# A change to a kernel

A Trainium2 kernel in raw Bass. Each change is traced through the code before it is run; then its result is given, and at the end why.

## The inputs

The reference program's inputs, by name, type and shape:

~~~text
x: float32 [4, 512, 256]
ctx_1024: float32 [4, 1024, 256]
mask_1x1xSxS2_ik0: int32 [1, 1, 512, 1024]
L0_attn_w_qkv: float32 [256, 3072]
L0_attn_w_o: float32 [1024, 256]
L0_attn_log_p: float32 [16, 1, 1]
L0_attn_log_a: float32 [16, 1, 1]
L0_attn_w1: float32 [32, 32]
L0_attn_b1: float32 [32]
L0_attn_w2: float32 [32, 16]
L0_attn_b2: float32 [16]
L0_xattn_Wq: float32 [256, 256]
L0_xattn_Wk: float32 [256, 256]
L0_xattn_Wv: float32 [256, 256]
L0_xattn_Wo: float32 [256, 256]
L0_xattn_bo: float32 [256]
L0_ffn_Wq: float32 [256, 512]
L0_ffn_Wk: float32 [256, 512]
L0_ffn_Ws: float32 [256, 40]
L0_ffn_Wd: float32 [256, 40]
L0_ffn_Wv: float32 [5, 256, 64]
L0_ffn_Wo: float32 [5, 64, 256]
L1_attn_W_qkv: float32 [768, 256]
L1_attn_W_o: float32 [256, 256]
L1_xattn_w_q: float32 [256, 256]
L1_xattn_b_q: float32 [256]
L1_xattn_w_k: float32 [256, 256]
L1_xattn_b_k: float32 [256]
L1_xattn_w_v: float32 [256, 256]
L1_xattn_b_v: float32 [256]
L1_xattn_w_o: float32 [256, 256]
L1_xattn_b_o: float32 [256]
L1_ffn_gate_w: float32 [32, 256]
L1_ffn_gate_bias: float32 [32]
L1_ffn_w_gate: float32 [32, 128, 256]
L1_ffn_w_up: float32 [32, 128, 256]
L1_ffn_w_down: float32 [32, 256, 128]
L1_ffn_sh_gate: float32 [256, 256]
L1_ffn_sh_up: float32 [256, 256]
L1_ffn_sh_down: float32 [256, 256]
~~~

## The kernel

This version passes the check below. Parts that the changes do not touch are left out, as marked.

~~~python
import itertools
import numpy as np
import concourse.bass as bass
from concourse import mybir
from contextlib import ExitStack
F32 = mybir.dt.float32
BF16 = mybir.dt.bfloat16
I32 = mybir.dt.int32
ALU = mybir.AluOpType
ACT = mybir.ActivationFunctionType
AX = mybir.AxisListType
P = 128
# ... lines 13 to 16 left out
BANK = 512
# ... lines 18 to 26 left out
def rope_pair_tables():
# ... lines 28 to 33 left out
    dims = [d for _, width in HEAD_GROUPS for d in range(HD) for _ in range(width)]
# ... lines 35 to 38 left out
    def link(self, ins):
        self.n += 1
        ins.then_inc(self.sem, 1)
        self.eng.wait_ge(self.sem, self.n)
# ... lines 43 to 65 left out
class Attn16:
    def __init__(self, name, nk, causal, masked, rope, cross):
        self.name, self.nk, self.causal, self.masked, self.rope, self.cross = name, nk, causal, masked, rope, cross
        self.nj = nk // P
        self.halves = nk // BANK
        if cross:
            self.tiles = [("k", t, f) for t in range(2) for f in range(self.halves)] + [("q", 0, 0), ("q", 1, 0)]
            self.split_order = [0, 1, 4, 2, 3, 5]
# ... lines 74 to 80 stand in the diff
        if causal:
            self.s_tiles = [(i, 0, (i + 1) * P) for i in range(NI)]
            self.units = [[j] for j in range(self.nj)]
        else:
            self.s_tiles = [(i, f * BANK, BANK) for i in range(NI) for f in range(self.halves)]
            self.units = [[2 * u, 2 * u + 1] for u in range(self.nj // 2)]
        self.half = self.nj // 2
        self.steps = 4 * self.nj + self.half
        self.ns = len(self.s_tiles)
        self.slots, self.slots_to = self.slot_order()
        self.tile_slot = {x[1:]: k for k, x in enumerate(self.slots) if x[0] == "s"}
        self.den_slot = {x[1]: k for k, x in enumerate(self.slots) if x[0] == "den"}
# ... lines 93 to 98 stand in the diff
            out.append((2 * (t // self.nj), t % self.nj))
        if t >= self.half:
            out.append((2 * ((t - self.half) // self.nj) + 1, (t - self.half) % self.nj))
        return out
    def first_step(self, m):
        return m * self.half
    def turn(self, t):
        return sum(len(self.pairs_at(x)) for x in range(t))
    def slot_order(self):
        ns, lead = self.ns, 4
        rate = 2 * ns // self.half
# ... lines 110 to 112 left out
        for t in range(self.steps + 3):
            g, r = divmod(t - self.half - self.nj - 1, self.nj)
# ... lines 115 to 118 left out
            g, r = divmod(t - self.half - self.nj - 2, self.nj)
# ... lines 120 to 123 left out
    def rows_after(self, t):
        def ready(t):
            return sum(self.tile_slot[h, self.ns - 1] < self.slots_to[t] for h in range(NH)) if t >= 0 else 0
        return range(ready(t - 1) if t > 0 else 0, ready(t))
# ... lines 128 to 134 stand in the diff
CE = Attn16("E", CTX, False, True, False, True)
CFG = {"B": CB, "D": CD, "E": CE}
QPART = [0, 0, 0, 1, 1, 2]
KPART = [0, 1, 2, 0, 1, 0]
STACKED = 16 * (len(QPART) + len(KPART))
HEAD_GROUPS = [(0, 2), (2, 2), (4, 4)]
GROUP_AT = {8 * t + first: 3 * t + gr for t in range(2) for gr, (first, _) in enumerate(HEAD_GROUPS)}
# ... lines 142 to 148 left out
EARLY = {"A": [3, 2, 1], "B": [0, 1], "C": [0, 1, 2], "D": [0, 1], "E": [0, 1]}
def decoder(nc, io, out, rounds=B):
    ctx = ExitStack()
    with ctx:
# ... lines 153 to 163 left out
        ident = sb("ident", [P, P])
# ... lines 165 to 172 left out
        half = sb("half", [P, NI])
# ... lines 174 to 184 left out
        bkE = sb("bkE", [P, 2])
# ... lines 186 to 193 left out
        w1A = sb("w1A", [P, 2, 64])
# ... lines 195 to 200 left out
        ps = ctx.enter_context(nc.psum_tensor("ps", [P, 8, BANK], F32))
# ... lines 202 to 220 left out
        next_xn = sem("next_xn")
        next_tr = sem("next_tr")
        next_T = sem("next_T")
        w_loaded = {s: sem(f"w_loaded_{s}") for s in "BCDE"}
# ... lines 225 to 231 stand in the diff
            with ExitStack() as inner:
                return fn(lambda name, shape, dt=F32: inner.enter_context(nc.sbuf_tensor(name, shape, dt)))
        NVAL = 4
        def attn16_mem(sb2):
# ... lines 236 to 245 left out
            m.update(scope(lambda sb3: dict(QP=sb3("QP", [P, 3, 2, S], BF16), KP=sb3("KP", [P, 3, 2, CTX], BF16),
                                            val=sb3("val", [P, NVAL, BANK]), rope=sb3("rope", [P, BANK]), rest=sb3("rest", [P, BANK]))))
# ... lines 248 to 250 left out
            m["PT"] = sb2("PT", [P, 2, 2, 2, BANK])
# ... lines 252 to 255 left out
        slot_of = {s: n % 2 for n, s in enumerate(ORDER)}
        def W(stage, first, cols):
            return wbuf[:, slot_of[stage], first:first + cols]
        def ln_stats(ch, rows, var, early=()):
            for i in set(range(NI)) - set(early):
                last = nc.vector.bn_stats(out=st6[:, i, :], in_=rows(i))
# ... lines 262 to 266 left out
        def ln_scaled(dve, ch, rows, powered, n, done):
# ... lines 268 to 271 left out
            for i in range(NI):
                nc.vector.tensor_scalar(xn[:, i, :], rows(i), mv[:, i, 0:1], rstd[:, i:i + 1],
                                        ALU.subtract, ALU.mult).then_inc(done, 1)
        def add_residual(stage, i, start):
            nc.tensor.matmul(y_tile(ps, stage, i), ident[:, :], x[:, i, :], start=start, stop=False, skip_group_check=(stage != "C"))
        def ln_dve(dve, ch, n, before):
            if before == "A":
# ... lines 279 to 281 left out
            rows = lambda i: y_tile(ps, before, i)
            ln_stats(ch, rows, ln_var, EARLY[before])
            ln_scaled(dve, ch, rows, ln_pow, n, ln_xn)
# ... lines 285 to 290 left out
        def ln_pool(pool, n):
            pool.wait_ge(ln_var, n + 1)
            nc.gpsimd.tensor_tensor(rstd[:, :], mv[:, :, 1], half[:, :], ALU.pow).then_inc(ln_pow, 1)
        xnTA = wbuf[:, 0, 2560:2560 + KD * S].rearrange("p (k c) -> p k c", k=KD)
        def next_pool(pool):
            pool.wait_ge(next_var, 1)
            nc.gpsimd.tensor_tensor(rstd[:, :], mv[:, :, 1], half[:, :], ALU.pow).then_inc(next_pow, 1)
        def next_pe(pe, k, bank):
# ... lines 299 to 302 left out
        def next_act(act, k, bank):
            act.wait_ge(next_tr, k + 1)
            nc.scalar.activation(xnTA[:, k, :], ps[:, bank, :], ACT.Copy).then_inc(next_T, 1)
        def keep_warm(count, bank=7):
            for _ in range(count):
                nc.tensor.matmul(ps[:, bank, :], identb[:, :], mneg[:, 0, 0:BANK], start=True, stop=True)
# ... lines 309 to 319 left out
        def a16_sp(sp, c):
            m = M16
            g = lambda n: sm[c.name, n]
            sp.dma_start(m["KS"][KR:KST, :, :].rearrange("p h n -> p (h n)").bitcast(mybir.dt.uint16), io["k_unit"].partition_broadcast(3)).then_inc(g("k_ones"), 16)
            for kind, t, gr in c.moves:
                n = S if kind == "q" else c.nk
                stack, parts, order = (m["QS"], m["QP"], QPART) if kind == "q" else (m["KS"], m["KP"], KPART)
                last = max(k for k, e in enumerate(c.split_order) if c.tiles[e][:2] == (kind, t))
                sp.wait_ge(g("split"), last + 1)
                first, width = HEAD_GROUPS[gr]
                for r, a in enumerate(order):
                    sp.dma_start(stack[HD * r:HD * (r + 1), 8 * t + first:8 * t + first + width, 0:n],
                                 parts[HD * first:HD * (first + width), a, t, 0:n]).then_inc(g(f"stack_in{3 * t + gr}"), 16)
        def a16_pool(pool, ch, c):
            vp = M16["VP"][:, 0:c.nj, :, :].rearrange("p j h d -> p (j h) d")
            ch.link(nc.gpsimd.memset(vp[:, :, HD:32], 0.0))
            nc.gpsimd.memset(vp[:, :, HD:HD + 1], 1.0).then_inc(sm[c.name, "v_zero"], 1)
        def a16_pe(pe, c, n):
            m = M16
            g = lambda s: sm[c.name, s]
            src = ctxT if c.cross else xnT
# ... lines 341 to 347 left out
            def project(e):
                kind, t, f = c.tiles[e]
                if e >= c.banks_deep:
                    pe.wait_ge(g("val"), e - c.banks_deep + 1)
# ... lines 352 to 359 left out
                last.then_inc(g("proj"), 1)
            def values(j):
                if j >= 2:
                    pe.wait_ge(g("v_up"), j - 1)
                for e in range(2):
                    jt = 2 * j + e
                    o = ps[:, 6 + j % 2, e * DM:(e + 1) * DM]
                    for k in range(KD):
                        last = nc.tensor.matmul(o, src[:, k, jt * P:(jt + 1) * P],
                                                W(c.name, wv + k * DM, DM), start=(k == 0), stop=(k == KD - 1 and not c.masked))
                    if c.masked:
                        last = nc.tensor.matmul(o, ones[:, :], bvE[0:1, :], start=False, stop=True)
                last.then_inc(g("v_mm"), 1)
# ... lines 373 to 392 left out
            pe.wait_ge(g("v_up"), c.nj // 2)
            pe.wait_ge(g("val"), len(c.tiles))
            keep_warm(WARM_STACK)
            plain = not (c.causal or c.masked)
            def scores(k):
                _, h, e = c.slots[k]
                if h in GROUP_AT and e == 0:
                    pe.wait_ge(g(f"stack_in{GROUP_AT[h]}"), STACKED)
# ... lines 401 to 406 left out
                last.then_inc(g("slot_mm"), 1)
            def den_turned(k):
# ... lines 409 to 413 left out
                last.then_inc(g("slot_mm"), 1)
            def inverse_spread(k):
# ... lines 416 to 420 left out
                last.then_inc(g("slot_mm"), 1)
            def fill(first, end):
                for k in range(first, end):
                    if k >= 2:
                        pe.wait_ge(g("slot_free"), k - 1)
# ... lines 426 to 439 left out
            def scores_t(t, x):
                k = c.turn(t) + x
                mp, j = c.pairs_at(t)[x]
                if k == 0:
                    pe.wait_ge(g("k_ones"), 16)
# ... lines 445 to 448 left out
                q0 = j * P if c.causal else 0
                for e in range(2):
                    o = ps[:, 2 + 2 * (k % 2) + e, 0:S - q0]
                    h = 2 * mp + e
                    last = nc.tensor.matmul(o, m["KS"][0:KST, h, j * P:(j + 1) * P], m["QS"][0:KST, h, q0:S],
# ... lines 454 to 456 left out
                    if c.masked:
                        last = nc.tensor.matmul(o, identb[:, :], mnegT[:, j, :], start=False, stop=True)
                last.then_inc(g("st_mm"), 1)
            def weighted(t):
                pe.wait_ge(g("exp"), c.turn(t + 1))
                for mp, j in c.pairs_at(t):
                    if j == 0 and mp >= 2:
                        pe.wait_ge(g("o_up"), mp - 1)
                    q0 = j * P if c.causal else 0
                    for e in range(2):
                        h = 2 * mp + e
                        r = 32 * (h % 4)
                        last = nc.tensor.matmul(ps[r:r + 32, 6, q0:S], m["VP"][:, j, h, :], m["PT"][:, mp % 2, j % 2, e, 0:S - q0],
# ... lines 470 to 498 left out
            pe.wait_ge(g("slot_free"), c.norm_slot[2] + 1)
# ... lines 500 to 509 left out
            pe.wait_ge(g("slot_free"), c.norm_slot[3] + 1)
# ... lines 511 to 513 left out
        def a16_act(act, c, n):
            m = M16
            g = lambda s: sm[c.name, s]
            def val(e):
                kind, t, f = c.tiles[e]
                act.wait_ge(g("proj"), e + 1)
# ... lines 520 to 525 stand in the diff
                    nc.scalar.activation(o, ps[:, c.bank(e), :], ACT.Copy).then_inc(g("val"), 1)
            def values(j):
                act.wait_ge(g("v_mm"), j + 1)
                nc.scalar.activation(m["VP"][:, 2 * j:2 * j + 2, :, 0:HD],
                                     ps[:, 6 + j % 2, :].rearrange("p (j h d) -> p j h d", j=2, d=HD), ACT.Copy).then_inc(g("v_up"), 1)
            if c.cross:
                for e in range(4):
                    val(e)
            ln_act(act, n)
            act.wait_ge(g("v_zero"), 1)
            values(0)
            if c.cross:
                for e in (4, 5):
                    val(e)
            for j in range(1, c.nj // 2):
                values(j)
            def row(h):
                act.wait_ge(g("m_mm"), h + 1)
                nc.scalar.activation(m["QS"][KR:KST, h, :], ps[KR:KST, 7, :], ACT.Copy).then_inc(g("m_row"), 1)
            def exponent(t, x):
                k = c.turn(t) + x
# ... lines 547 to 554 left out
            def gather(t):
                for mp, j in c.pairs_at(t):
                    if j == c.nj - 1:
                        act.wait_ge(g("pv"), t + 1)
                        if mp == 0:
                            for gr in GROUP_AT.values():
                                act.wait_ge(g(f"stack_in{gr}"), STACKED)
                        r = 64 * (mp % 2)
                        nc.scalar.activation(m["OT"][r:r + 64, mp // 2, :], ps[r:r + 64, 6, :], ACT.Copy).then_inc(g("o_up"), 1)
            for h in c.rows_after(0):
                row(h)
            for t in range(c.steps):
                exponent(t, 0)
                if t:
                    for h in c.rows_after(t):
                        row(h)
                if len(c.pairs_at(t)) == 2:
                    exponent(t, 1)
                if t:
                    gather(t - 1)
            gather(c.steps - 1)
# ... lines 576 to 583 stand in the diff
            for k, e in enumerate(c.split_order):
                kind, t, f = c.tiles[e]
                if c.rope:
                    dve.wait_ge(g("proj"), e + 1)
                    b0 = c.bank(e)
                    if e >= 1:
                        dve.wait_ge(g("split"), e)
                    ch.link(nc.vector.tensor_tensor(m["rope"][:, :], ps[:, b0 + 1, :], sinD[:, :], ALU.mult))
                    ch.link(nc.vector.tensor_tensor(m["val"][:, e % NVAL, :], ps[:, b0, :], cosD[:, :], ALU.mult))
                    nc.vector.tensor_tensor(m["val"][:, e % NVAL, :], m["val"][:, e % NVAL, :], m["rope"][:, :], ALU.add).then_inc(g("val"), 1)
                dve.wait_ge(g("val"), e + 1)
                if c.masked and kind == "q":
                    ch.link(nc.vector.tensor_tensor(m["val"][:, e % NVAL, :], m["val"][:, e % NVAL, :], live[:, :], ALU.mult))
# ... lines 597 to 603 stand in the diff
                if c.masked:
                    nc.vector.tensor_tensor_reduce(ps[:, k % 2, 0:w], ps[:, k % 2, 0:w], mneg[:, i, f:f + w], 1.0, NEG, ALU.add, ALU.max,
                                                   m["mx"][:, h % 2, i, f // BANK:f // BANK + 1]).then_inc(g("slot_free"), 1)
                    return
                nc.vector.tensor_reduce(m["mx"][:, h % 2, i, f // BANK:f // BANK + 1], ps[:, k % 2, 0:w], AX.X, ALU.max,
                                        negate=True).then_inc(g("slot_free"), 1)
            def negated(h):
                dve.wait_ge(g("slot_free"), c.tile_slot[h, c.ns - 1] + 1)
                if c.halves == 2:
                    ch.link(nc.vector.tensor_tensor(m["nm"][:, :], m["mx"][:, h % 2, :, 0], m["mx"][:, h % 2, :, 1], ALU.max if c.masked else ALU.min))
# ... lines 614 to 616 left out
                parts(lambda a: m["nmp"][:, h % 2, :, a], nm, m["nr"][:, :], g("m_parts"))
                dve.wait_ge(g("m_parts"), h + 1)
            for k, slot in enumerate(c.slots):
                dve.wait_ge(g("slot_mm"), k + 1)
                if slot[0] == "s":
                    maximum(k)
                    if slot[2] == c.ns - 1:
                        negated(slot[1])
                elif slot[0] == "den":
                    nc.vector.reciprocal(m["rq"][:, :, :], ps[:, k % 2, 0:4 * NI].rearrange("p (i e) -> p i e", i=NI)).then_inc(g("slot_free"), 1)
                    dve.wait_ge(g("slot_free"), k + 1)
                    if slot[1]:
                        dve.wait_ge(g("slot_mm"), c.norm_slot[slot[1] - 1] + 1)
                    nc.vector.tensor_copy(m["rqs"][:, :, :, :], spread(m["rq"][:, :, :], 3, [P, NI, 4, 32])).then_inc(g("recip"), 1)
                else:
                    gq = slot[1]
                    nc.vector.tensor_tensor(m["ON"][:, gq, :], m["OT"][:, gq, :], ps[:, k % 2, :], ALU.mult).then_inc(g("slot_free"), 1)
# ... lines 634 to 643 left out
        def named(prefix, *names):
            if prefix in STAGES:
                for n in names:
                    sm[prefix, n] = sem(f"{n}_{prefix}")
# ... lines 648 to 666 left out
        def two_of_five(ch, v, groups, one, left, best, mask):
            first_largest(ch, v, groups, mask, best)
            ch.link(nc.vector.scalar_tensor_tensor(out=left, in0=mask, scalar=NEG, in1=v, op0=ALU.mult, op1=ALU.add))
            first_largest(ch, left, groups, one, best)
            ch.link(nc.vector.tensor_tensor(mask, mask, one, ALU.add))
        CH, CW, CN = 8, 64, 5
# ... lines 673 to 709 left out
        def c_pe(pe, _, n, st):
# ... lines 711 to 724 left out
            def project(x):
                if x >= 3:
                    pe.wait_ge(g("qk_up"), x - 2)
# ... lines 728 to 732 left out
                last.then_inc(g("qk_mm"), 1)
            def scores(s):
# ... lines 735 to 738 left out
                if i == 0:
                    pe.wait_ge(g("qk_up"), 2 * q + 2)
                if s >= 2:
                    pe.wait_ge(g("exp"), 2 * (s - 1))
                for e in range(2):
                    r = CW * e
                    nc.tensor.matmul(ps[:, 2 * (s % 2) + e, :], m["qk"][r:r + CW, q, i * P:(i + 1) * P], m["qk"][r:r + CW, 4 + q, :],
                                     start=True, stop=True).then_inc(g("s_mm"), 1)
            def turn(s):
# ... lines 748 to 754 left out
            def weighted(q):
                pe.wait_ge(g("pt_up"), 2 * NI * (q + 1))
                if q <= 1:
                    pe.wait_ge(g("v_up"), NI * (q + 1))
# ... lines 759 to 778 left out
            pe.wait_ge(g("qk_up"), 8)
# ... lines 780 to 814 left out
        def c_act(act, _, n, st):
# ... lines 816 to 819 left out
            for i in range(NI):
                act.wait_ge(g("xv_mm"), i + 1)
                nc.scalar.activation(m["xv"][:, i, :], ps[:, 1 + i, 0:320], ACT.Copy).then_inc(g("xv_up"), 1)
            for x, e in enumerate(C_TILES):
                act.wait_ge(g("qk_mm"), x + 1)
                nc.scalar.activation(m["qk"][:, e, :], ps[:, 5 + x % 3, :], ACT.Copy, scale=CW ** -0.5 if e < 4 else 1.0).then_inc(g("qk_up"), 1)
            def up(s):
                q, i = divmod(s, NI)
                for e in range(2):
# ... lines 829 to 831 left out
                    nc.scalar.activation(m["PT"][:, q % 2, e, :, i * P:(i + 1) * P],
                                         ps[:, 4 + e, :].rearrange("p (j q) -> p j q", j=NI), ACT.Copy).then_inc(g("pt_up"), 1)
# ... lines 834 to 850 left out
        def mix(ch, part, i, done):
# ... lines 852 to 856 left out
            half = m["part"][:, 0:2 * w].rearrange("p (e c) -> p e c", e=2)
            val = spread(m["xv"][:, i, :].rearrange("p (e k) -> p e k", e=CN), 2, shape)
# ... lines 859 to 862 left out
            nc.vector.tensor_tensor(m["V"][:, i, h0 * CW:(h0 + nh) * CW], half[:, 0, :], by[:, 4, :], ALU.add).then_inc(sm["C", "v_up"], 1)
            ch.eng.wait_ge(sm["C", "v_up"], done)
# ... lines 865 to 880 left out
        def c_dve(dve, ch, n, st):
# ... lines 882 to 889 left out
            def masked(s):
# ... lines 891 to 898 left out
            def maximum(s):
                for e in range(2):
                    x = 2 * s + e
                    dve.wait_ge(g("s_mm"), x + 1)
# ... lines 903 to 1063 left out
        def f_act(act, _, n, st):
# ... lines 1065 to 1068 left out
            for e in range(NE + NSH):
                if e in F_NEXT_T:
                    next_act(act, e - F_NEXT_T[0], 4 + e % 2)
                if e == NSH:
                    act.wait_ge(g("ct_mm"), 1)
                    nc.scalar.activation(m["cT"][:, :], ps[0:96, 5, :], ACT.Copy).then_inc(g("ct_up"), 1)
# ... lines 1075 to 1078 left out
        def f_dve(dve, ch, n, st):
            m = MF
            g = lambda s: sm["F", s]
            def gate():
# ... lines 1083 to 1111 left out
                ch.link(nc.vector.tensor_tensor(f2("rest"), f2("mb"), m["cp"][:, :, 0, :], ALU.subtract))
                ch.link(nc.vector.tensor_copy(m["cp"][:, :, 1, :], f2("rest")))
                nc.vector.tensor_tensor(m["cp"][:, :, 2, :], f2("rest"), m["cp"][:, :, 1, :], ALU.subtract).then_inc(g("comb"), 1)
# ... lines 1115 to 1135 left out
        EXTRA["F"] = dict(pe=f_pe, act=f_act, dve=f_dve, pool=lambda pool, *_: next_pool(pool), sp=f_sp)
        AH, AW = 16, 64
        AQ, AU = 16, 8
        A_TI = list(range(NI))[::-1]
        SA_R = [4, 2, 1, 1]
        CH_R = [8, 4, 4, 4]
        CHUNKS = [(i, r) for i in A_TI for r in range(0, AQ, CH_R[i])]
        NCHUNK = len(CHUNKS)
# ... lines 1144 to 1151 stand in the diff
        TRI_L = [(i + 1) * P for i in range(NI)]
        def a1_mem(sb2):
            return dict(V=sb2("a_V", [P, NI, AH * AW]), X=sb2("a_X", [P, 16 * S]), Y=sb2("a_Y", [P, NI * AQ * P]),
                        fin=sb2("a_fin", [P, 4, CH_MAX]), nm=sb2("a_nm", [P, 4, AQ]), den=sb2("a_den", [P, 4, AQ]))
        M2 = scope(a1_mem)
        spare = wbuf[:, 1, :]
        M2["wo"] = spare[:, 0:KT_A * DM].rearrange("p (t c) -> p t c", t=KT_A)
        M2["OT"] = spare[:, KT_A * DM:KT_A * (DM + P)].rearrange("p (t c) -> p t c", t=KT_A)
        M2["qk"] = M2["X"][:, :].rearrange("p (e c) -> p e c", e=16)
        M2["hid"] = [M2["X"][:, k * 4 * BANK:(k + 1) * 4 * BANK].rearrange("p (g c) -> p g c", g=4) for k in range(2)]
        M2["w"] = M2["Y"][:, 0:KD * AC].rearrange("p (k c) -> p k c", k=KD)
        M2["x"] = M2["Y"][:, KD * AC:KD * AC + NI * DM].rearrange("p (i c) -> p i c", i=NI)
        even = M2["Y"][:, :].rearrange("p (j q c) -> p j q c", j=NI, q=AQ)
        odd = M2["X"][:, 8 * BANK:16 * BANK].rearrange("p (j q c) -> p j q c", j=2, q=AQ)
        third = ctxT[:, :, :].rearrange("p k (q c) -> p (k q) c", c=P)
        M2["PT"] = {(i, j): even[:, j] if i % 2 else (odd[:, j] if j < 2 else third) for i in range(NI) for j in range(i + 1)}
        M2["rot"] = M2["fin"][:, 0, :].rearrange("p (a b c) -> p a b c", a=2, b=2)
# ... lines 1169 to 1174 stand in the diff
        A_UNITS = [(n, q) for n, (i, _) in enumerate(CHUNKS) for q in range(0, CH_R[i], 2 * SA_R[i])]
        NU = len(A_UNITS)
        FIRST = [min(k for k in range(NU) if A_UNITS[k][0] == n) for n in range(NCHUNK)] + [NU, NU + 1, NU + 2]
        LAST = [f - 1 for f in FIRST[1:NCHUNK + 1]]
        A_TURNS = [[(q, j) for q in range(0, CH_R[i], 4) for j in range(i + 1)] for i, _ in CHUNKS]
        ROWS_TO = [sum(CH_R[i] for i, _ in CHUNKS[:n]) for n in range(NCHUNK + 1)]
        TILE_END = {i: max(n for n in range(NCHUNK) if CHUNKS[n][0] == i) for i in range(NI)}
        V_HEADS = [4, 2, 1, 1]
        VALUES_AT = [[0, 0], [0, 0, 1, 1], [0, 0, 1, 1, 2, 2, 3, 3], [0, 1, 2, 3, 4, 4, 5, 5]]
        def turn_banks():
            after = [[] for _ in range(NU + 4)]
            for c in range(NCHUNK):
                units = range(FIRST[c + 2], FIRST[c + 3])
                n = len(A_TURNS[c])
                for k in range(n):
                    after[units[k * len(units) // n]].append(("turn", c, k))
                i = CHUNKS[c][0]
                if TILE_END[i] == c:
                    at = [units[-1] + 1 + d for d in VALUES_AT[i]]
                    for v, u in enumerate(at):
                        after[u].append(("values", i, v))
                    after[at[-1] + 1].append(("out", i, 0))
# ... lines 1197 to 1202 stand in the diff
        kt_act = ctx.enter_context(nc.semaphore("kt_act"))
        kt_dve = ctx.enter_context(nc.semaphore("kt_dve"))
        first_loaded = ctx.enter_context(nc.semaphore("first_loaded"))
        def load_ctx(sp, b):
            sp.dma_start(ctxT[:, :, :], io["ctxT"][bass.ds(b, 1), :, :].rearrange("o (k p) j -> p (o k) j", p=P)).then_inc(ctx_loaded, 16)
        def a_sp(sp, b, n, st):
            g = lambda s: sm["A", s]
            def store(hq, k):
                i = A_TI[k]
                L = (i + 1) * P
                sp.wait_ge(g("s_up"), NI * hq + k + 1)
                rows = sk[i].rearrange("(u h) (q j) -> h q u j", u=AU, q=AQ)
                for hh in range(4):
                    sp.dma_start(rows[4 * hq + hh], M2["Ss"][i][:, hh * L:(hh + 1) * L]).then_inc(g(f"out{i}"), 16)
            def stored(i):
# ... lines 1218 to 1224 stand in the diff
            store(NI - 1, 0)
            store(NI - 1, 1)
            stored(3)
            load(0)
            load(1)
            store(NI - 1, 2)
            stored(2)
            load(2)
            store(NI - 1, 3)
            stored(1)
# ... lines 1235 to 1241 stand in the diff
        def a_pe(pe, _, n, st):
            g = lambda s: sm["A", s]
            m = M2
            HW = AH * AW
            def project(e):
                if e >= 4:
                    pe.wait_ge(g("rope"), e // 2 - 1)
                grp, r = divmod(e, 4)
                kind, hf = divmod(r, 2)
                col = kind * HW + (2 * grp + hf) * P
# ... lines 1252 to 1254 left out
                last.then_inc(g("qk_mm"), 1)
            def values(e):
                if e < 4:
                    pe.wait_ge(g("rope"), 7 + e // 2)
                else:
                    pe.wait_ge(g("v_up"), e - 3)
                i, f = divmod(e, 2)
                for k in range(KD):
                    last = nc.tensor.matmul(ps[:, 4 + e % 4, :], xnTA[:, k, i * P:(i + 1) * P],
                                            m["w"][:, k, 2 * HW + f * BANK:2 * HW + (f + 1) * BANK], start=(k == 0), stop=(k == KD - 1))
                last.then_inc(g("v_mm"), 1)
            def scores(hq, k):
                i = A_TI[k]
                if k == 0:
                    pe.wait_ge(g("qk_up"), 2 * (hq + 1))
                if hq or k:
                    pe.wait_ge(g("s_up"), NI * hq + k)
# ... lines 1272 to 1275 left out
                                                m["qk"][r:r + 32, 4 * hq + 2 + hf, 0:(i + 1) * P], start=(hf == 0), stop=(hf == 1),
                                                tile_position=(r, 0))
                last.then_inc(g("s_mm"), 1)
            def up(k):
# ... lines 1280 to 1294 stand in the diff
                        rows = slice(32 * e, 32 * e + 32)
                        for b in range(2):
                            t0 = BACK - i * P - AU * (r + q0 + b * R + q)
                            last = nc.tensor.matmul(ps[64 * b:64 * b + 64, A_UP + e, q * L:(q + 1) * L], w1A[rows, 1, :], kerA[rows, t0:t0 + L],
                                                    start=False, stop=True, tile_position=(32 * e, 64 * b), skip_group_check=True)
                last.then_inc(g("w1"), 1)
            def down(k):
                c, _ = A_UNITS[k]
                i, _, _, L = chunk(c)
                w = SA_R[i] * L
                pe.wait_ge(g("gelu"), k + 1)
                if k:
                    pe.wait_ge(g("mixed"), 2 * k)
                for e in range(4):
                    for b in range(2):
                        rows = slice(64 * b, 64 * b + 64)
                        last = nc.tensor.matmul(ps[32 * e:32 * e + 32, A_DOWN + b, 0:w], w2A[rows, :], m["hid"][k % 2][rows, e, 0:w],
                                                start=True, stop=True, tile_position=(64 * b, 32 * e))
                last.then_inc(g("w2"), 1)
            def turn(y, c, k):
                _, _, _, L = chunk(c)
                q0, j = A_TURNS[c][k]
                if k == 0:
# ... lines 1318 to 1324 stand in the diff
                for t, j, e in itertools.product(range(V_HEADS[i]), range(i + 1), range(2)):
                    h, r = 2 * (V_HEADS[i] * v + t) + e, AW * e
                    rhs = m["PT"][i, j].rearrange("p q (u h) -> p h q u", h=AH)[:, h]
                    o = ps[r:r + AW, A_TURN + y % 2, t * P:(t + 1) * P].rearrange("p (q u) -> p q u", u=AU)
                    last = nc.tensor.matmul(o, m["V"][:, j, h * AW:(h + 1) * AW], rhs, start=(j == 0), stop=(j == i), tile_position=(0, r))
                last.then_inc(g("bank_mm"), 1)
            def out_product(y, i):
                pe.wait_ge(g("bank_up"), BANK_OF["values", i, len(VALUES_AT[i]) - 1] + 1)
                for t in range(KT_A):
                    last = nc.tensor.matmul(ps[:, A_TURN + y % 2, 0:DM], m["OT"][:, t, :], m["wo"][:, t, :], start=(t == 0), stop=(t == KT_A - 1))
                last.then_inc(g("bank_mm"), 1)
            for e in range(8):
                project(e)
            for hq in range(NI):
                for k in range(NI):
                    scores(hq, k)
                    if hq < 2:
# ... lines 1342 to 1351 stand in the diff
                else:
                    if k + 1 < NU:
                        up(k + 1)
                    if k < NU:
                        down(k)
                for y in range(BANKS_TO[k], BANKS_TO[k + 1]):
# ... lines 1358 to 1360 left out
                    if what == "turn":
                        turn(y, a, b)
                    elif what == "values":
# ... lines 1364 to 1366 left out
        def a_act(act, _, n, st):
            g = lambda s: sm["A", s]
            m = M2
            for hq in range(NI):
                for k in range(NI):
                    i = A_TI[k]
                    L = (i + 1) * P
                    act.wait_ge(g("s_mm"), NI * hq + k + 1)
                    if hq:
                        act.wait_ge(g(f"out{i}"), 16 * 4 * hq)
                    nc.scalar.activation(m["Ss"][i].rearrange("p (h l) -> p h l", h=4), ps[:, 0:4, 0:L], ACT.Copy,
                                         scale=AW ** -0.5).then_inc(g("s_up"), 1)
                    if hq >= 2:
                        e = NI * (hq - 2) + k
                        act.wait_ge(g("v_mm"), e + 1)
                        nc.scalar.activation(m["V"][:, e // 2, (e % 2) * BANK:(e % 2 + 1) * BANK], ps[:, 4 + e % 4, :], ACT.Copy).then_inc(g("v_up"), 1)
            def weights(c):
# ... lines 1384 to 1390 stand in the diff
                c, _ = A_UNITS[k]
                i, _, _, L = chunk(c)
                w = SA_R[i] * L
                act.wait_ge(g("w1"), k + 1)
                if k >= 2:
                    act.wait_ge(g("w2"), k - 1)
                nc.scalar.activation(m["hid"][k % 2][:, :, 0:w], ps[:, A_UP:A_UP + 4, 0:w], ACT.Gelu, bias=b1A[:, 0:1]).then_inc(g("gelu"), 1)
                if k == LAST[c] and c:
                    weights(c - 1)
            weights(NCHUNK - 1)
        def a_dve(dve, ch, n, st):
            g = lambda s: sm["A", s]
            m = M2
            for r in range(8):
# ... lines 1405 to 1407 left out
                dve.wait_ge(g("qk_mm"), 2 * r + 2)
                if r >= 2:
                    dve.wait_ge(g("qk_up"), r - 1)
# ... lines 1411 to 1413 left out
                nc.vector.tensor_tensor(t2, x1, sinA[:, :], ALU.mult).then_inc(g("rope"), 1)
                dve.wait_ge(g("rope"), r + 1)
                nc.vector.tensor_tensor(o1, o1, t1, ALU.subtract)
                nc.vector.tensor_tensor(o2, o2, t2, ALU.add).then_inc(g("qk_up"), 1)
            dve.wait_ge(x_stored, 16)
            ch.link(nc.vector.tensor_copy(x[:, :, :], m["x"]))
            def refined(k):
                c, q0 = A_UNITS[k]
                i, r, _, L = chunk(c)
                R, slot = SA_R[i], c % 4
# ... lines 1424 to 1435 stand in the diff
                    ch.link(last)
                    nm = m["nm"][:, slot, 0:CH_R[i]]
                    nc.vector.tensor_scalar(nm, nm, -1.0, None, ALU.mult).then_inc(g("negm"), 1)
            def normal(c):
                _, _, R, L = chunk(c)
                slot = c % 4
# ... lines 1442 to 1448 stand in the diff
                if k < NU:
                    refined(k)
                if k in LAST[1:]:
                    normal(LAST.index(k) - 1)
                if k == NU:
                    normal(NCHUNK - 1)
                for y in range(BANKS_TO[k], BANKS_TO[k + 1]):
                    what, a, b = A_BANKS[y]
                    bank = ps[:, A_TURN + y % 2, :]
                    dve.wait_ge(g("bank_mm"), y + 1)
                    if what == "turn":
                        q, j = A_TURNS[a][b]
                        first = CHUNKS[a][1] + q
                        nc.vector.tensor_copy(m["PT"][CHUNKS[a][0], j][:, first:first + 4, :], bank.rearrange("p (q c) -> p q c", q=4)).then_inc(g("bank_up"), 1)
                    elif what == "values":
                        nt = V_HEADS[a]
                        nc.vector.tensor_copy(m["OT"][:, nt * b:nt * b + nt, :], bank[:, 0:nt * P].rearrange("p (t q) -> p t q", t=nt)).then_inc(g("bank_up"), 1)
                    else:
                        nc.vector.tensor_tensor(x[:, a, :], x[:, a, :], bank[:, 0:DM], ALU.add).then_inc(g("bank_up"), 1)
                        dve.wait_ge(g("bank_up"), y + 1)
                        if a in EARLY["A"]:
                            ch.link(nc.vector.bn_stats(out=st6[:, a, :], in_=x[:, a, :]))
            dve.wait_ge(g("bank_up"), len(A_BANKS))
        EXTRA["A"] = dict(pe=a_pe, act=a_act, dve=a_dve, pool=lambda *_: None, sp=a_sp)
# ... lines 1473 to 1482 left out
        def more_sp(sp):
            sp.dma_start(gateW[:, :, :], io["gateW"].rearrange("(k p) e -> p k e", p=P)).then_inc(setup_loaded, 16)
            sp.dma_start(gateB[:, :], io["gateB"].partition_broadcast(P)).then_inc(x_stored, 16)
            sp.dma_start(w1A[:, :, :], io["w1A"].rearrange("p (a c) -> p a c", a=2)).then_inc(setup_loaded, 16)
# ... lines 1487 to 1492 left out
            def link(ins):
                n[0] += 1
                ins.then_inc(kt_dve, 1)
                dve.wait_ge(kt_dve, n[0])
# ... lines 1497 to 1507 left out
        def more_act(act):
# ... lines 1509 to 1512 left out
            nc.scalar.activation(m["la"][:, :], m["la"][:, :], ACT.Ln, bias=1.0).then_inc(kt_act, 1)
            act.wait_ge(kt_dve, 4)
            nc.scalar.activation(m["kt"][:, :], m["dist"][:, :], ACT.Ln, bias=1.0, scale=m["r"][:, 1:2]).then_inc(kt_act, 1)
# ... lines 1516 to 1525 left out
        SETUP_MORE.update(sp=more_sp, pool=more_pool, dve=more_dve, act=more_act)
# ... lines 1527 to 1538 left out
        def setup_pool(pool):
            nc.gpsimd.memset(half[:, :], -0.5)
            for t in (ident, selden, SU["cf"][:, 0, :], SU["cf"][:, 1, :]):
                nc.gpsimd.memset(t[:, :] if t is ident or t is selden else t, 0.0).then_inc(setup_pool_sem, 1)
# ... lines 1543 to 1553 left out
        def setup_vector(dve):
# ... lines 1555 to 1570 left out
            for i in range(NI):
                nc.vector.tensor_scalar(SU["dg"][:, i * P:(i + 1) * P], ident[:, :], livec[:, i:i + 1], None, ALU.mult).then_inc(setup_dve, 1)
# ... lines 1573 to 1580 left out
        def setup_scalar(act):
            act.wait_ge(setup_pe_sem, 1)
            nc.scalar.activation(live[:, :], ps[:, 0, :], ACT.Copy).then_inc(setup_act, 1)
# ... lines 1584 to 1589 left out
        def _(sp):
# ... lines 1591 to 1597 left out
            with sp.Fori(0, rounds) as b:
                if ORDER:
                    load_weights(sp, ORDER[0])
                for n, s in enumerate(STAGES):
# ... lines 1602 to 1610 left out
                    if s == "B":
                        clear_all(sp, [sem_b for (stage, _), sem_b in sm.items() if stage == "B"])
# ... lines 1613 to 1616 left out
        def _(pool):
# ... lines 1618 to 1635 left out
        def _(act):
# ... lines 1637 to 1654 left out
        def _(dve):
# ... lines 1656 to 1675 left out
        def _(pe):
# ... lines 1677 to 1775 left out
~~~

## The check

Each version is built for the chip and then run in the instruction-level simulator with its race detector on. The run must end, and the outputs must be finite and agree with the reference within bounds. A version can fail by a data race, a semaphore race, a deadlock, NaN or inf, wrong values, a read of memory that it has not written, or a refusal by the build. The simulator fills memory that was never written with NaN and refuses most reads of bytes that still belong to an earlier tile.

## Change 1, to the kernel above

~~~diff
--- before.py
+++ after.py
@@ -74,7 +74,7 @@
         else:
             self.tiles = [(kind, t, 0) for t in range(2) for kind in "kq"]
             self.split_order = [0, 1, 2, 3]
-        self.moves = [(kind, t, gr) for t in range(2) for kind, gr in (("k", 0), ("k", 1), ("q", 0), ("q", 1), ("k", 2), ("q", 2))]
+        self.moves = [(kind, t, gr) for t in range(2) for kind, gr in (("k", 0), ("q", 0), ("k", 1), ("q", 1), ("k", 2), ("q", 2))]
         self.step = 2 if rope else 1
         self.s_banks = [0, 1]
         self.banks_deep = 4 if cross else 6 // self.step
@@ -93,6 +93,8 @@
         self.norm_slot = {x[1]: k for k, x in enumerate(self.slots) if x[0] == "norm"}
     def bank(self, e):
         return 2 + e % 4 if self.cross else self.step * e % 6
+    def cast_by_act(self, kind):
+        return self.cross and (kind == "k" or not self.masked)
     def pairs_at(self, t):
         out = []
         if t < 4 * self.nj:
@@ -128,7 +130,7 @@
 NH = 16
 HD = 16
 NE, NSH = 32, 2
-WARM_LN, WARM_T, WARM_STACK = 22, 6, 8
+WARM_LN, WARM_T, WARM_STACK = 22, 6, 3
 NRING = 6
 CB = Attn16("B", CTX, False, False, False, True)
 CD = Attn16("D", S, True, False, True, False)
@@ -225,7 +227,7 @@
         sm = {}
         for c in CFG:
             if c in STAGES:
-                for n in ("proj", "val", "split", "v_mm", "v_up", "v_zero", "k_ones", *(f"stack_in{gr}" for gr in GROUP_AT.values()), "slot_mm", "slot_free",
+                for n in ("proj", "cast", "val", "split", "v_mm", "v_up", "v_zero", "k_ones", *(f"stack_in{gr}" for gr in GROUP_AT.values()), "slot_mm", "slot_free",
                           "m_parts", "m_mm", "m_row", "st_mm", "exp", "pv", "o_up", "recip", "y_mm"):
                     sm[c, n] = sm["B", n] if c == "D" and "B" in STAGES else sem(f"{n}_{c}")
         def scope(fn):
@@ -520,6 +522,12 @@
                 if e >= NVAL:
                     act.wait_ge(g("split"), e - NVAL + 1)
                 o = m["val"][:, e % NVAL, :]
+                if c.cast_by_act(kind):
+                    top = m["QP"][:, 0, t, :] if kind == "q" else m["KP"][:, 0, t, f * BANK:(f + 1) * BANK]
+                    if c.masked:
+                        nc.scalar.activation(top, ps[:, c.bank(e), :], ACT.Identity, bias=bkE[:, t:t + 1]).then_inc(g("cast"), 1)
+                    else:
+                        nc.scalar.activation(top, ps[:, c.bank(e), :], ACT.Copy).then_inc(g("cast"), 1)
                 if c.masked:
                     nc.scalar.activation(o, ps[:, c.bank(e), :], ACT.Identity, bias=(bqE if kind == "q" else bkE)[:, t:t + 1]).then_inc(g("val"), 1)
                 else:
@@ -576,8 +584,9 @@
         def a16_dve(dve, ch, c):
             m = M16
             g = lambda s: sm[c.name, s]
-            def parts(dst, src, rest, last_sem):
-                ch.link(nc.vector.tensor_copy(dst(0), src))
+            def parts(dst, src, rest, last_sem, cast=False):
+                if not cast:
+                    ch.link(nc.vector.tensor_copy(dst(0), src))
                 ch.link(nc.vector.tensor_tensor(rest, src, dst(0), ALU.subtract))
                 ch.link(nc.vector.tensor_copy(dst(1), rest))
                 nc.vector.tensor_tensor(dst(2), rest, dst(1), ALU.subtract).then_inc(last_sem, 1)
@@ -597,7 +606,9 @@
                 if k >= 1:
                     dve.wait_ge(g("split"), k)
                 dst = (lambda a: m["QP"][:, a, t, :]) if kind == "q" else (lambda a: m["KP"][:, a, t, f * BANK:(f + 1) * BANK])
-                parts(dst, m["val"][:, e % NVAL, :], m["rest"][:, :], g("split"))
+                if c.cast_by_act(kind):
+                    dve.wait_ge(g("cast"), e + 1)
+                parts(dst, m["val"][:, e % NVAL, :], m["rest"][:, :], g("split"), c.cast_by_act(kind))
             def maximum(k):
                 _, h, e = c.slots[k]
                 i, f, w = c.s_tiles[e]
@@ -1144,8 +1155,9 @@
         CH_MAX = max(CH_R[i] * (i + 1) * P for i in range(NI))
         BACK = 504
         A_UP, A_DOWN, A_TURN = 0, 4, 6
+        WARM_EXP, WARM_LOAD = 9, 14
         sk = [nc.dram_tensor(f"scores{i}", (AU * AH, AQ * (i + 1) * P), F32, kind="Internal").ap() for i in range(NI)]
-        named("A", "rope", "qk_mm", "qk_up", "s_mm", "s_up", "v_mm", "v_up", "out0", "out1", "out2", "out3", "fin0", "fin1", "fin2", "fin3",
+        named("A", "rope", "qk_mm", "qk_up", "s_mm", "s_up", "v_mm", "v_up", "out0", "out1", "out2", "out3", "fin0", "fin1", "fin2", "fin3", "fin_half", *(f"fin{c}" for c in range(8, 14)),
               "w1", "gelu", "w2", "mixed", "negm", "exp", "prob", "bank_mm", "bank_up")
         KT_A = AH * AW // P
         AC = 3 * AH * AW
@@ -1169,6 +1181,14 @@
         M2["Ss"] = [M2["fin"][:, 3, 0:4 * TRI_L[0]], M2["fin"][:, 3, 512:512 + 4 * TRI_L[1]], M2["fin"][:, 2, 0:4 * TRI_L[2]],
                     M2["fin"][:, 1, 0:4 * TRI_L[3]]]
         M1 = M2
+        SMALL = min(n for n, (i, _) in enumerate(CHUNKS) if i < 2)
+        def loaded(c):
+            return f"fin{c % 4 if c < SMALL else c}"
+        def fin(c):
+            if c < SMALL:
+                return M2["fin"][:, c % 4, :]
+            half = (c - SMALL) % 2 * (CH_MAX // 2)
+            return M2["fin"][:, (c - SMALL) // 2, half:half + CH_MAX // 2]
         def chunk(n):
             i, r = CHUNKS[n]
             return i, r, CH_R[i], (i + 1) * P
@@ -1197,6 +1217,7 @@
             order = [u for us in after for u in us]
             return order, [sum(len(us) for us in after[:n]) for n in range(NU + 5)]
         DOWN_FIRST = [FIRST[c + 1] - 1 for c in range(NCHUNK - 1) if FIRST[c + 1] == LAST[c + 1]]
+        EXP_GAPS = [LAST[c] + 1 for c in range(1, SMALL)]
         A_BANKS, BANKS_TO = turn_banks()
         BANK_OF = {u: k for k, u in enumerate(A_BANKS)}
         kt_ready = ctx.enter_context(nc.semaphore("kt_ready"))
@@ -1218,7 +1239,11 @@
                 sp.wait_ge(g(f"out{i}"), 16 * AH)
             def load(c):
                 i, r, R, L = chunk(c)
-                sp.dma_start(M2["fin"][:, c % 4, 0:R * L], sk[i][:, r * L:(r + R) * L]).then_inc(g(f"fin{c % 4}"), 16)
+                if c == 0:
+                    sp.dma_start(fin(c)[:, 0:R * L // 2], sk[i][:, r * L:r * L + R * L // 2]).then_inc(g(loaded(c)), 16)
+                    sp.dma_start(fin(c)[:, R * L // 2:R * L], sk[i][:, r * L + R * L // 2:(r + R) * L]).then_inc(g("fin_half"), 16)
+                else:
+                    sp.dma_start(fin(c)[:, 0:R * L], sk[i][:, r * L:(r + R) * L]).then_inc(g(loaded(c)), 16)
             for hq in range(NI - 1):
                 for k in range(NI):
                     store(hq, k)
@@ -1235,7 +1260,8 @@
             stored(0)
             load(3)
             for c in range(4, NCHUNK):
-                sp.wait_ge(g("bank_mm"), BANK_OF["turn", c - 4, len(A_TURNS[c - 4]) - 1] + 1)
+                left = c - 4 if c < SMALL else 4 + (c - SMALL) // 2
+                sp.wait_ge(g("bank_mm"), BANK_OF["turn", left, len(A_TURNS[left]) - 1] + 1)
                 load(c)
             sp.wait_ge(g("bank_mm"), BANK_OF["values", 2, len(VALUES_AT[2]) - 1] + 1)
             load_ctx(sp, b)
@@ -1280,15 +1306,17 @@
                 c, q0 = A_UNITS[k]
                 i, r, _, L = chunk(c)
                 R = SA_R[i]
-                if k == FIRST[c]:
-                    pe.wait_ge(g(f"fin{c % 4}"), 16 * (c // 4 + 1))
+                if k == 1:
+                    pe.wait_ge(g("fin_half"), 16)
+                elif k == FIRST[c]:
+                    pe.wait_ge(g(loaded(c)), 16 if c >= SMALL else 16 * (c // 4 + 1))
                 if k:
                     pe.wait_ge(g("gelu"), k)
                 for e in range(4):
                     rows = slice(32 * e, 32 * e + 32)
                     for b in range(2):
                         first = (q0 + b * R) * L
-                        nc.tensor.matmul(ps[64 * b:64 * b + 64, A_UP + e, 0:R * L], w1A[rows, 0, :], m["fin"][rows, c % 4, first:first + R * L],
+                        nc.tensor.matmul(ps[64 * b:64 * b + 64, A_UP + e, 0:R * L], w1A[rows, 0, :], fin(c)[rows, first:first + R * L],
                                          start=True, stop=False, tile_position=(32 * e, 64 * b), skip_group_check=True)
                 for q in range(R):
                     for e in range(4):
@@ -1318,7 +1346,7 @@
                     pe.wait_ge(g("prob"), c + 1)
                 for q in range(4):
                     last = nc.tensor.transpose(ps[:, A_TURN + y % 2, q * P:(q + 1) * P],
-                                               m["fin"][:, c % 4, (q0 + q) * L + j * P:(q0 + q) * L + (j + 1) * P], ident[:, :])
+                                               fin(c)[:, (q0 + q) * L + j * P:(q0 + q) * L + (j + 1) * P], ident[:, :])
                 last.then_inc(g("bank_mm"), 1)
             def weighted(y, i, v):
                 pe.wait_ge(g("bank_up"), BANK_OF["turn", TILE_END[i], len(A_TURNS[TILE_END[i]]) - 1] + 1)
@@ -1342,10 +1370,15 @@
                         project(8 + NI * hq + k)
                     else:
                         values(NI * (hq - 2) + k)
+            pe.wait_ge(g("v_up"), 5)
+            keep_warm(WARM_LOAD, bank=A_DOWN)
             pe.wait_ge(g("s_up"), 4 * NI)
             up(0)
             pe.wait_ge(g("v_up"), 8)
             for k in range(NU + 4):
+                if k in EXP_GAPS:
+                    pe.wait_ge(g("mixed"), 2 * k)
+                    keep_warm(WARM_EXP, bank=A_DOWN)
                 if k in DOWN_FIRST:
                     down(k)
                     up(k + 1)
@@ -1384,7 +1417,7 @@
                 _, _, R, L = chunk(c)
                 act.wait_ge(g("negm"), c + 1)
                 for q in range(R):
-                    row = m["fin"][:, c % 4, q * L:(q + 1) * L]
+                    row = fin(c)[:, q * L:(q + 1) * L]
                     nc.scalar.activation(row, row, ACT.Exp, bias=m["nm"][:, c % 4, q:q + 1],
                                          accum_out=m["den"][:, c % 4, q:q + 1]).then_inc(g("exp"), 1)
             for k in range(NU):
@@ -1424,12 +1457,12 @@
                 dve.wait_ge(g("w2"), k + 1)
                 for b in range(2):
                     first = q0 + b * R
-                    rows = m["fin"][:, slot, first * L:(first + R) * L]
+                    rows = fin(c)[:, first * L:(first + R) * L]
                     nc.vector.tensor_tensor(rows, rows, ps[:, A_DOWN + b, 0:R * L], ALU.add).then_inc(g("mixed"), 1)
                 for b in range(2):
                     dve.wait_ge(g("mixed"), 2 * k + b + 1)
                     for q in range(q0 + b * R, q0 + b * R + R):
-                        row = m["fin"][:, slot, q * L:(q + 1) * L]
+                        row = fin(c)[:, q * L:(q + 1) * L]
                         t0 = BACK - i * P - AU * (r + q)
                         last = nc.vector.tensor_tensor_reduce(row, row, biasA[:, t0:t0 + L], 1.0, NEG, ALU.add, ALU.max, m["nm"][:, slot, q:q + 1])
                 if k == LAST[c]:
@@ -1442,7 +1475,7 @@
                 dve.wait_ge(g("exp"), ROWS_TO[c + 1])
                 ch.link(nc.vector.reciprocal(m["den"][:, slot, 0:R], m["den"][:, slot, 0:R]))
                 for q in range(R):
-                    row = m["fin"][:, slot, q * L:(q + 1) * L]
+                    row = fin(c)[:, q * L:(q + 1) * L]
                     last = nc.vector.tensor_scalar(row, row, m["den"][:, slot, q:q + 1], None, ALU.mult)
                 last.then_inc(g("prob"), 1)
             for k in range(NU + 4):
~~~

### Trace

1. Hunks in order.
 - `moves` swaps q group 0 with k group 1.
 - `cast_by_act(kind)` is new.
 - WARM_STACK goes from 8 to 3.
 - Semaphore `cast` is added for the 16-head stages.
 - ACT `val` gains a bf16 write of QP/KP part 0.
 - DVE `parts` can skip its first copy, and its caller waits on `cast`.
 - Stage A gets WARM_EXP, WARM_LOAD and semaphores `fin_half` and `fin8` to `fin13`.
 - `loaded(c)` and `fin(c)` map chunks from SMALL on to half slots.
 - `EXP_GAPS` is new.
 - `load(0)` is split in two.
 - `load(c)` waits on the turn of chunk `left`.
 - PE waits change, and `keep_warm` is issued on bank A_DOWN = 4.
 - All uses of `m["fin"][:, c % 4]` in the unit pipeline become `fin(c)`.

2. Moves. Cross tiles are e0, e1 = k t0; e2, e3 = k t1; e4 = q t0; e5 = q t1, with `split_order` [0,1,4,2,3,5]. Waits on `split` are k0: 2, q0: 3, k1: 2, q1: 3, k2: 2, q2: 3 for t = 0, then 5 and 6 for t = 1. DVE never waits on these DMAs within that sequence, so order cannot block. Each group still gets 6 q and 3 k DMAs, 9 × 16 = 144 = STACKED. Both operands of a group are covered by one full count.

3. Cast counts. Stage B is cross and unmasked: ACT casts e = 0..5 in order, so `cast` reaches 6. DVE takes e = 0,1,4,2,3,5 and waits for e+1 = 1,2,5,3,4,6. Stage E is masked: only k, e = 0..3, counts 1 to 4; its q tiles pass `cast=False`, which suits them because `live` is multiplied in afterwards. Stage D is not cross, so it neither increments nor waits. It shares B's `cast` object, and B's semaphores are cleared through `clear_all`. Counts agree.

4. Are the cast values right? For E k, top is Identity with `bkE[:, t:t+1]`, the same affine as `val`, rounded to bf16. For B it is a Copy. `rest = src - dst(0)` then takes exactly that rounded part. ACT reads PSUM and writes bf16 to SBUF, which is legal. Shapes are 512 columns on both sides, as S and BANK are both one bank.

5. Could PE overwrite the bank between the two ACT reads? `project(e)` waits on `val` e-3, and `val` is incremented by the second ACT instruction. The Trainium skill's PSUM page says ScalarE's queue is strict FIFO, so the cast read precedes it. e = 4 goes to bank 2 after `val` 1. Could SP read part 0 early? It waits on `split`, whose DVE producer follows the `cast` wait, so the ordering is transitive.

6. QP/KP live in an inner scope that other buffers may share, and ACT now writes KP before `ln_act`. Does a previous stage still use those bytes? The cast waits on `proj`, a PE increment issued after all PE work of the earlier stage. In D, DVE reads of OT end in ON writes, which PE waits for through `slot_free` at `norm_slot`. The stack DMAs are awaited by `stack_in`. In A, turn copies and normals are awaited through `bank_up` and `prob` before the last products. What the printed DVE tails do later is PSUM and x work. The exact aliases are in left-out lines; the printed orderings cover the users that can be seen.

7. Chunk geometry. CHUNKS: i=3 gives c 0..3 (R 4, L 512), i=2 gives c 4..7 (L 384), i=1 gives c 8..11 (L 256), i=0 gives c 12, 13 (R 8, L 128). NCHUNK = 14 and SMALL = 8. Column counts are 2048, 1536, 1024, 1024; CH_MAX = 2048 and a half is 1024, so small chunks fit exactly. `fin8`..`fin13` cover every small chunk name.

8. Slot reuse. c 8, 9 go to slot 0 with left 4; c 10, 11 to slot 1 with left 5; c 12, 13 to slot 2 with left 6. Slot 0 last held chunk 4 in columns 0..1535, touching both halves, and both loads wait for the last turn of chunk 4. Chunk 4's exp and normal precede `prob`, which precedes its turns. Chunk 7 stays in slot 3, untouched. Waits: c < 8 needs 16 or 32 on `fin{c%4}`; c ≥ 8 needs 16 on its own semaphore. No semaphore has two loads in flight.

9. `nm` and `den` still use c % 4. Chunk 12 is now loaded after turn 6 only, while `den` slot 0 belongs to chunk 8. Can exp(12) overwrite `den` before normal(8) reads it? LAST[9] = 17 is where DVE runs normal(8); refined(20) comes later on DVE and its `negm` gates exp(12). DVE is strict FIFO. For `nm`, DVE waits on `exp` ROWS_TO[9] inside normal(8) before refined(20) writes it. Both hazards are ordered.

10. Split load. Unit 0 is q0 = 0, R = 1, columns 0..1023; unit 1 is q0 = 2, columns 1024..2047. The first DMA covers 0..1023 with `fin0`, the second 1024..2047 with `fin_half`. `up(1)` waits for 16 on `fin_half`; DVE reaches unit 1 only through `w2` 2. Chunk 4 then raises `fin0` to 32 after turn 0, so counts do not mix. Slot 0 holds none of the `Ss` tiles.

11. `keep_warm(14, bank=4)` after `v_up` 5. Values e = 0 and 4 use bank 4; `v_up` 5 says e = 4 was read out. e = 5..7 use banks 5..7. Scores use 0..3. The bank is free. `up(0)` writes banks 0..3, and `down(0)` later overwrites bank 4 with `start=True`. Its operands `identb` and `mneg` are filled in left-out setup; if ACT or DVE fill them, PE has since waited on `v_up` and `qk_up`, which follow setup on those queues.

12. EXP_GAPS = 4, 6, 8, 10, 12, 14, 16. At k = 4 PE waits for `mixed` 8: refined(3) needs `w2` 4, from down(3), issued in iteration 3. DVE's earlier bank waits concern iterations up to 2, already issued. At k = 16, `mixed` 32 likewise needs down(15). No cycle. Bank 4 was last read by unit k-1's add, which is inside that count. The PSUM page warns about different row tiles in one bank; the full-array warm matmul shares rows with every neighbouring tile, and down puts only the b = 0 row tile in bank 4.

13. Other uses: `left` never rises above the old c - 4, so no load waits longer. `half` inside `fin` is local. Nine more semaphores (cast for B and E, and seven in A) are added; the total cannot be formed from the printed lines.

14. Weighing: the riskiest new accesses are the early ACT write to KP, ordered by `act.wait_ge(g("proj"), e + 1)`, and the half-slot loads, closed by the `left` wait. Remaining doubt lies in hidden aliases, `mneg`'s setup and the semaphore total. The forecast is a pass.

Verdict before the run: it passes the check (chance of passing: 80 in 100).

### Result

The version passed the check. It also gave the right result on a Trainium2 chip.

## Why change 1 passed

A near version failed with a semaphore race:

~~~text
SemaphoreRace: PE (I-5035) waits for semaphore $229 fin0_A >= 16, which can be met by SP (I-174) (incremented it to 16) and also by SP (I-175) (incremented it to 32): on hardware the wait may pass after either.
~~~

From that version to this one (the hunks that bear on the fault; 7 others are left out):

~~~diff
--- before.py
+++ after.py
@@ -1158,5 +1158,5 @@
         WARM_EXP, WARM_LOAD = 9, 14
         sk = [nc.dram_tensor(f"scores{i}", (AU * AH, AQ * (i + 1) * P), F32, kind="Internal").ap() for i in range(NI)]
-        named("A", "rope", "qk_mm", "qk_up", "s_mm", "s_up", "v_mm", "v_up", "out0", "out1", "out2", "out3", "fin0", "fin1", "fin2", "fin3",
+        named("A", "rope", "qk_mm", "qk_up", "s_mm", "s_up", "v_mm", "v_up", "out0", "out1", "out2", "out3", "fin0", "fin1", "fin2", "fin3", "fin_half", *(f"fin{c}" for c in range(8, 14)),
               "w1", "gelu", "w2", "mixed", "negm", "exp", "prob", "bank_mm", "bank_up")
         KT_A = AH * AW // P
@@ -1182,4 +1182,12 @@
                     M2["fin"][:, 1, 0:4 * TRI_L[3]]]
         M1 = M2
+        SMALL = min(n for n, (i, _) in enumerate(CHUNKS) if i < 2)
+        def loaded(c):
+            return f"fin{c % 4 if c < SMALL else c}"
+        def fin(c):
+            if c < SMALL:
+                return M2["fin"][:, c % 4, :]
+            half = (c - SMALL) % 2 * (CH_MAX // 2)
+            return M2["fin"][:, (c - SMALL) // 2, half:half + CH_MAX // 2]
         def chunk(n):
             i, r = CHUNKS[n]
@@ -1232,8 +1240,9 @@
             def load(c):
                 i, r, R, L = chunk(c)
-                for n in range(2 if c == 0 else 1):
-                    w = R * L // (2 if c == 0 else 1)
-                    sp.dma_start(M2["fin"][:, c % 4, n * w:(n + 1) * w],
-                                 sk[i][:, r * L + n * w:r * L + (n + 1) * w]).then_inc(g(f"fin{c % 4}"), 16)
+                if c == 0:
+                    sp.dma_start(fin(c)[:, 0:R * L // 2], sk[i][:, r * L:r * L + R * L // 2]).then_inc(g(loaded(c)), 16)
+                    sp.dma_start(fin(c)[:, R * L // 2:R * L], sk[i][:, r * L + R * L // 2:(r + R) * L]).then_inc(g("fin_half"), 16)
+                else:
+                    sp.dma_start(fin(c)[:, 0:R * L], sk[i][:, r * L:(r + R) * L]).then_inc(g(loaded(c)), 16)
             for hq in range(NI - 1):
                 for k in range(NI):
@@ -1297,10 +1307,8 @@
                 i, r, _, L = chunk(c)
                 R = SA_R[i]
-                if k == 0:
-                    pe.wait_ge(g("fin0"), 16)
-                elif k == 1:
-                    pe.wait_ge(g("fin0"), 32)
+                if k == 1:
+                    pe.wait_ge(g("fin_half"), 16)
                 elif k == FIRST[c]:
-                    pe.wait_ge(g(f"fin{c % 4}"), 16 * (c // 4 + 1 + (c % 4 == 0)))
+                    pe.wait_ge(g(loaded(c)), 16 if c >= SMALL else 16 * (c // 4 + 1))
                 if k:
                     pe.wait_ge(g("gelu"), k)
~~~

The riskiest place is the split load of chunk 0. Two DMAs are issued back to back with no wait between them, and PE starts `up(0)` once the first half is in.

In the near version both halves incremented `fin0`, and PE waited with `pe.wait_ge(g("fin0"), 16)`. The message names that wait (I-5035) and the two SP instructions that can meet it, I-174 and I-175. They are the two halves: `load(0)` is the first load to increment `fin0`, and its two DMAs bring it to 16 and to 32.

The deciding rule comes from the message: an increment that a wait did not count must not be able to meet it. It is safe when it is ordered after the wait or after the increments that the wait counted. The Trainium skill's DMA page gives the hardware ground: engines finish independently, so with two DMAs on one semaphore, a count of 16 can be made up from both while the first has not fully landed.

Here the second half ends in `.then_inc(g("fin_half"), 16)` and unit 1 waits with `if k == 1: pe.wait_ge(g("fin_half"), 16)`. Only the first half can bring `fin0` to 16. Chunk 4, the next user of `fin0`, is loaded after the last turn of chunk 0, so its wait for 32 is also unambiguous.

The half slots follow the same rule. Chunks 8 and 9 share slot 0 but count on `fin8` and `fin9`, and both wait for chunk 4's last turn before overwriting it.

The trace in hindsight. The forecast was right. Step 10 decided it: columns 0 to 1023 count on `fin0`, columns 1024 to 2047 on `fin_half`, and chunk 4 comes after chunk 0's turns. Step 8 closed the half slots.

Step 2 is false in "6 q and 3 k DMAs, 9 × 16 = 144 = STACKED". `KPART` has six entries, so a group gets 6 + 6 = 12 DMAs, and `STACKED` is 16 × 12 = 192. The conclusion stands, since each group is still covered by its full count.

Step 6 rested on left-out aliases, step 11 on left-out setup of `mneg` and `identb`, and step 13 left the semaphore total open. The pass settles these for the check, and the chip run gave the right result.

To carry over. When one load is split into two DMAs so that a consumer can start on the first part, check that each part's wait is on a semaphore that no DMA in flight increments without being counted by that wait, unless that DMA is ordered after the wait or after the increments that the wait counted.
